# A change to a kernel

A Trainium2 kernel in raw Bass. Each change is traced through the code before it is run; then its result is given, and at the end why.

## The inputs

From the reference program:

~~~python
kernel_name = 'mk_dlrm_tower_d1_rec_r8_67cc8b'
~~~

The reference program's inputs, by name, type and shape:

~~~text
r_dense_x: float32 [2048, 128]
ids: int32 [2048, 26]
tbl_0: float32 [12500, 128]
tbl_1: float32 [1250, 128]
tbl_2: float32 [1000, 128]
tbl_3: float32 [125000, 128]
tbl_4: float32 [12500, 128]
tbl_5: float32 [1000, 128]
tbl_6: float32 [12500, 128]
tbl_7: float32 [1250, 128]
tbl_8: float32 [1000, 128]
tbl_9: float32 [1250, 128]
tbl_10: float32 [1000, 128]
tbl_11: float32 [12500, 128]
tbl_12: float32 [12500, 128]
tbl_13: float32 [1250, 128]
tbl_14: float32 [1250, 128]
tbl_15: float32 [12500, 128]
tbl_16: float32 [12500, 128]
tbl_17: float32 [1250, 128]
tbl_18: float32 [1250, 128]
tbl_19: float32 [1250, 128]
tbl_20: float32 [1250, 128]
tbl_21: float32 [1250, 128]
tbl_22: float32 [1250, 128]
tbl_23: float32 [1000, 128]
tbl_24: float32 [1250, 128]
tbl_25: float32 [1250, 128]
W_top1: float32 [479, 512]
b_top1: float32 [512]
W_top2: float32 [512, 256]
b_top2: float32 [256]
W_top3: float32 [256, 1]
~~~

## The kernel

This version passes the check below. Lines that stand in the diff are not repeated here, as marked.

~~~python
from contextlib import ExitStack
import concourse.bass as bass
from concourse import mybir
F32 = mybir.dt.float32
F32R = mybir.dt.float32r
I32 = mybir.dt.int32
ALU = mybir.AluOpType
ACT = mybir.ActivationFunctionType
P = 128
NF = 26
NV = NF + 1
D = 128
B = 2048
TILES = 4
CS = TILES * P
CHUNKS = B // CS
QUAD = 32
Q = P // QUAD
GROUPS = P // Q
ROUND = 8
ROUNDS = GROUPS // ROUND
PAIRS = NV * (NV - 1) // 2
KZ = 3
KP = PAIRS // KZ
H1, H2 = 512, 256
N1, N2 = H1 // P, H2 // P
TURN = 4
LOOKED = {1: 10, 2: 8, 5: 8, 7: 10, 8: 8, 10: 8, 23: 8}
LF = list(LOOKED)
NL = len(LF)
LP = 125
HALF = 2
HS = HALF * P
PART = {f: LOOKED[f] // 2 for f in LF}
PARTS = max(PART.values())
TURNS = [(0, 3, 6, 9), (12, 15, 18, 21), (13, 16, 19, 22), (11, 14, 17, 20), (4, 24, 25, 26)]
ROWS = [f for t in TURNS for f in t]
GATHERED = [f for f in ROWS if f < NF]
DENSE_SLOT = ROWS.index(NF)
# ... lines 40 to 55 stand in the diff
    out, at = [], 0
    while at < len(batch):
        n = 1
        while at + n < len(batch) and (n == 1 or batch[at + n] - batch[at + n - 1] == batch[at + 1] - batch[at]):
            n += 1
        if n == 2 and len(batch) - at > 2:
            n = 1
# ... lines 63 to 70 stand in the diff
    with ExitStack() as ctx:
        def sb(name, shape, dt=F32):
            return ctx.enter_context(nc.sbuf_tensor(name, shape, dt))
        def psum(name, shape):
            return ctx.enter_context(nc.psum_tensor(name, shape, F32))
        def sem(name):
            return ctx.enter_context(nc.semaphore(name))
        idx = sb("idx", [P, TILES, NF], I32)
        rows = sb("rows", [P, 2, len(ROWS), D])
        xt = sb("xt", [P, TILES, P, QUAD])
# ... lines 81 to 88 stand in the diff
        w2s = sb("w2s", [P, N1, H2])
        w3s = sb("w3s", [P, N2])
        b1s = sb("b1s", [P, N1])
        b2s = sb("b2s", [P, N2])
        ident = sb("ident", [P, P])
        table_at = {f: sum(LOOKED[g] for g in LF[:i]) for i, f in enumerate(LF)}
        table_hi = sb("table_hi", [LP, sum(LOOKED.values()), D], F32R)
        table_lo = sb("table_lo", [LP, sum(LOOKED.values()), D], F32R)
        masks = sb("masks", [LP, 2, PARTS, HS], F32R)
        ids_b = sb("ids_b", [LP, 2, HS], I32)
        row_int = sb("row_int", [LP, 2, PARTS * 2], I32)
# ... lines 100 to 106 stand in the diff
        s_gathered = [sem(f"s_gathered{s}") for s in range(2)]
        s_tile_open = sem("s_tile_open")
        s_dense = [sem(f"s_dense{s}") for s in range(2)]
        s_weights = sem("s_weights")
        s_table = [sem(f"s_table{i}") for i in range(NL)]
        s_table_hi = sem("s_table_hi")
        s_table_lo = sem("s_table_lo")
        s_row_int = sem("s_row_int")
        s_row_no = sem("s_row_no")
        s_ids = [sem(f"s_ids{i}") for i in range(2)]
        s_mask = [sem(f"s_mask{e}") for e in range(2)]
        s_mask_used = sem("s_mask_used")
        s_zero = sem("s_zero")
# ... lines 120 to 126 stand in the diff
        s_shared = [sem(f"s_shared{b}") for b in range(2)]
        s_taken = [sem(f"s_taken{b}") for b in range(2)]
        s_y = sem("s_y")
        s_out = sem("s_out")
        def xt_columns(k, grp):
            return xt[:, k, grp * Q:(grp + 1) * Q, 0:NF]
        def xt_blocks(k, grp):
            return xt[:, k, grp * Q:(grp + 1) * Q, :].rearrange("p q f -> p (q f)")
        def slot_tiles(c, k):
# ... lines 136 to 150 stand in the diff
            return (c * NL + ((NL + v) // 2 + 1)) * 16
# ... lines 152 to 170 stand in the diff
        def load_ids(sp, c, v):
            f = LF[v % NL]
            at = c * CS + (v // NL + 1) * HS
            slot = (v + 1) % 2
            sp.dma_start(ids_b[:, slot, :], ids_t[f:f + 1, bass.ds(at, HS)].to_broadcast([LP, HS])).then_inc(s_ids[slot], 16)
        def next_ids(sp, c, v):
            sp.wait_ge(s_mask[1], lookups(c, v) - 1)
            load_ids(sp, c, v)
        @block.sync
        def _(sp):
            for k in range(TILES):
                sp.dma_start(idx[:, k, :], ids[k * P:(k + 1) * P, :]).then_inc(s_idx[k], 16)
            for s in range(2):
                sp.dma_start(rows[:, s, DENSE_SLOT, :], dense[s * P:(s + 1) * P, :]).then_inc(s_dense[s], 16)
            for i, f in enumerate(LF):
                n = LOOKED[f] * D
                at = table_at[f] * D
                for p0, p1 in ((0, 112), (112, LP)):
                    sp.dma_start(arrive[p0:p1, at:at + n],
# ... lines 190 to 195 stand in the diff
            with nc.allow_non_contiguous_dma(reason="small vectors, one value per partition"):
                sp.dma_start(w3s[:], w3.rearrange("(c p) o -> p (c o)", p=P)).then_inc(s_weights, 16)
                sp.dma_start(b1s[:], b1.rearrange("(c p) -> p c", p=P)).then_inc(s_weights, 16)
                sp.dma_start(b2s[:], b2.rearrange("(c p) -> p c", p=P)).then_inc(s_weights, 16)
            for v in range(2 - NL, 2):
                next_ids(sp, 0, v)
            def chunk(c):
                for k in range(TILES):
# ... lines 204 to 210 stand in the diff
                        sp.wait_ge(s_turned[k % 2], turned(c, k, BATCHES))
                        sp.dma_start(rows[:, k % 2, DENSE_SLOT, :],
                                     dense[bass.ds(c * CS + (k + 2) * P, P), :]).then_inc(s_dense[k % 2], 16)
            with sp.Fori(0, CHUNKS - 1) as c:
                chunk(c)
            chunk(CHUNKS - 1)
            sp.wait_ge(s_out, 16 * (CHUNKS + 1))
        @block.gpsimd
        def _(pool):
            pool.memset(ident[:], 0.0).then_inc(s_zero, 1)
            pool.wait_ge(s_zero, 1)
            pool.affine_select(out=ident[:], in_=ident[:], compare_op=ALU.not_equal, fill=1.0, base=0,
                               pattern=[[-1, P]], channel_multiplier=1).then_inc(s_ident, 1)
            for n, i in row_kind.items():
                last = pool.iota(row_int[:, i, 0:n], pattern=[[1, n]], base=0, channel_multiplier=n)
            last.then_inc(s_row_int, 1)
            with pool.Fori(0, CHUNKS) as c:
                for k in range(TILES):
                    pool.wait_ge(s_idx[k], (c + 1) * 16)
                    pool.wait_ge(s_turned[k % 2], turned(c, k, 0))
                    pool.sem_inc(s_tile_open, 1)
                    for slot, f in enumerate(ROWS):
                        if f == NF:
                            continue
                        pool.indirect_dma_start(
                            rows[:, k % 2, slot, :], None, tables[f],
                            bass.IndirectOffsetOnAxis(ap=idx[:, k, f:f + 1], axis=0),
                        ).then_inc(s_gathered[k % 2], 16)
        @block.tensor
        def _(pe):
            def turn(c, k, i):
# ... lines 242 to 273 stand in the diff
                for j in range(ROUND):
                    grp = i * ROUND + j
# ... lines 276 to 339 stand in the diff
                        if kind == "T":
# ... lines 341 to 361 stand in the diff
            for q in quads:
                p0 = q * QUAD
                last = copy(gram[p0:p0 + NV, :, k, i * ROUND:(i + 1) * ROUND].rearrange("p g s -> p s g"),
                            gram_ps[p0:p0 + NV, r % 2, :, q * NF:(q + 1) * NF])
            last.then_inc(done[r % 2], 1)
        def shared_done(eng, c, u):
# ... lines 368 to 446 stand in the diff
                slot = (v + 1) % 2
                if e == 0:
                    dve.wait_ge(s_ids[slot], ids_value(c, v))
                if v > -NL:
# ... lines 451 to 488 stand in the diff
    import concourse.bacc as bacc
    from concourse.bass_utils import run_bass_kernel_spmd as run
    nc = bacc.Bacc("TRN2", target_bir_lowering=False, num_devices=1)
    arrays, a = {}, {}
    for name in _INS:
        x = np.ascontiguousarray(inputs[name])
        arrays[f"in_{name}"] = x
        a[name] = nc.dram_tensor(f"in_{name}", x.shape, mybir.dt.from_np(x.dtype), kind="ExternalInput").ap()
    arrays["in_ids_t"] = np.ascontiguousarray(inputs["ids"].T)
    ids_t = nc.dram_tensor("in_ids_t", (NF, B), mybir.dt.from_np(arrays["in_ids_t"].dtype), kind="ExternalInput").ap()
    y = nc.dram_tensor("out_y", (B, 1), F32, kind="ExternalOutput").ap()
    build(nc, a["r_dense_x"], a["ids"], ids_t, [a[f"tbl_{f}"] for f in range(NF)], a["W_top1"], a["b_top1"],
          a["W_top2"], a["b_top2"], a["W_top3"], y)
    r = run(nc, [arrays], core_ids=[0])
    return r.results[0]["out_y"]
~~~

## The check

Each version is built for the chip and then run in the instruction-level simulator with its race detector on. The run must end, and the outputs must be finite and agree with the reference within bounds. A version can fail by a data race, a semaphore race, a deadlock, NaN or inf, wrong values, a read of memory that it has not written, or a refusal by the build. The simulator fills memory that was never written with NaN and refuses most reads of bytes that still belong to an earlier tile. The race detector takes semaphore waits and drains, with what follows from them, as order. Queue order serves between TensorE's matmuls and transposes, except in the row-tile case below; on another engine it does not order a compute instruction's write after an earlier compute instruction's read, whatever the distance. It also counts as data races, when nothing orders them, two engines on one PSUM bank and 32-partition quadrant, reads included; two matmuls from different row tiles of one tiling mode into one bank and quadrant; and two Pool instructions in which different Q7 cores both read or both write the same 16 partitions, the cores being counted from each operand's start partition. A wait on an engine's compute instruction covers its earlier compute instructions. Most reads of SBUF or PSUM bytes last written under another tensor's name are refused, padding included.

## Change 1, to the kernel above

~~~diff
--- before.py
+++ after.py
@@ -40,16 +40,18 @@
 NG = len(GATHERED)
 BATCHES = len(TURNS)
 PACKS = -(-NF // TURN)
-AHEAD0, PACK0 = NL, 2 * NL
-Z0 = PACK0 + PACKS
+Z0 = PACKS
 L10 = Z0 + KZ
 L20 = L10 + N1
 L30 = L20 + N2
 USES = L30 + 1
 BANK_USES = [-(-USES // 2), USES // 2]
-BEFORE = [NL // 2, NL - NL // 2]
-AHEAD_USES = [sum(1 for u in range(AHEAD0, PACK0) if u % 2 == b) for b in range(2)]
-STEPS = ["T0", "T1", "L0", "T2", "L1", "T3", "L2", "T4", "L3", "G0", "L4", "G1", "L5", "G2", "L6", "G3"]
+FIRST_STEPS = [
+    "T0 E0 E1 L0 E2 E3 L1 T1 E4 E5 L2 E6 T2 L3 E7 E8 T3 L4 E9 T4 L5 G0 E10 L6 G1 G2 E11 G3".split(),
+    "T0 E12 L0 T1 L1 E13 T2 L2 T3 L3 E14 T4 L4 E15 G0 L5 G1 E16 L6 G2 G3".split(),
+]
+LATER_STEPS = "T0 L0 T1 L1 T2 L2 T3 L3 T4 L4 G0 L5 G1 L6 G2 G3".split()
+LAST_STEPS = "T0 T1 T2 T3 T4 G0 G1 G2 G3".split()
 assert KP * KZ == PAIRS and KP <= P and NV <= QUAD and D == P and LP * max(LOOKED.values()) == 1250
 assert sorted(ROWS + LF) == list(range(NV)) and NL % 2 == 1 and TILES == 2 * HALF
 def runs(batch):
@@ -63,8 +65,22 @@
         out.append((at, batch[at], batch[at + 1] - batch[at] if n > 1 else 1, n))
         at += n
     return out
+def in_first(c):
+    return isinstance(c, int) and c == 0
 def in_last(c):
     return isinstance(c, int) and c == CHUNKS - 1
+def lookup_halves(c, k):
+    if in_last(c) and k >= HALF:
+        return []
+    return [divmod(k * NL + j, 2) for j in range(NL)]
+def tile_steps(c, k):
+    halves = lookup_halves(c, k)
+    for name in FIRST_STEPS[k] if k < HALF else LATER_STEPS if halves else LAST_STEPS:
+        kind, n = name[0], int(name[1:])
+        if kind == "L":
+            yield kind, *halves[n]
+        elif not (kind == "E" and in_first(c)):
+            yield kind, n, 0
 def pair_start(g):
     return g * NV - g * (g + 1) // 2
 def build(nc, dense, ids, ids_t, tables, w1, b1, w2, b2, w3, y):
@@ -81,8 +97,9 @@
         gram = sb("gram", [P, NF, TILES, GROUPS])
         packed = sb("packed", [P, Q, PAIRS])
         zt = sb("zt", [KP, KZ, CS])
+        xd = sb("xd", [P, CS])
         h1 = sb("h1", [P, N1, CS])
-        h2 = sb("h2", [P, N2, CS])
+        h2 = packed[:, :, :].rearrange("p q z -> p (q z)")[:, 0:N2 * CS].rearrange("p (n s) -> p n s", n=N2)
         y_row = sb("y_row", [1, CS])
         w1z = sb("w1z", [KP, KZ, H1])
         w1d = sb("w1d", [P, H1])
@@ -100,7 +117,8 @@
         row_no = sb("row_no", [LP, 2, PARTS * 2])
         arrive = xt[0:LP, HALF:TILES, :, :].rearrange("p t s f -> p (t s f)")
         row_kind = {n: i for i, n in enumerate(sorted(set(LOOKED.values())))}
-        turn_ps = psum("turn_ps", [P, 2, TURN, P])
+        turn_ps = psum("turn_ps", [P, TURN, P])
+        look_ps = psum("look_ps", [P, CS])
         gram_ps = psum("gram_ps", [P, 2, ROUND, P])
         shared_ps = psum("shared_ps", [P, 2, CS])
         s_idx = [sem(f"s_idx{k}") for k in range(TILES)]
@@ -120,7 +138,10 @@
         s_ident = sem("s_ident")
         s_pads = sem("s_pads")
         s_turned = [sem(f"s_turned{s}") for s in range(2)]
-        s_xt = [sem(f"s_xt{b}") for b in range(2)]
+        s_xt = sem("s_xt")
+        s_xd = sem("s_xd")
+        s_look = sem("s_look")
+        s_look_taken = sem("s_look_taken")
         s_gram = [sem(f"s_gram{b}") for b in range(2)]
         s_gram_act = [sem(f"s_gram_act{b}") for b in range(2)]
         s_gram_dve = [sem(f"s_gram_dve{b}") for b in range(2)]
@@ -136,15 +157,12 @@
             return c * (TILES // 2) + k // 2
         def turned(c, k, n):
             return slot_tiles(c, k) * BATCHES + (n + 1)
-        def bank_batches(c, u, n):
-            return c * (TILES * BATCHES // 2) + (u // 2 + n + 1)
+        def batches(c, k, n):
+            return c * (TILES * BATCHES) + (k * BATCHES + n + 1)
         def half_rounds(c, r):
             return c * (TILES * ROUNDS // 2) + r // 2
         def shared_uses(c, u):
-            if u < 0:
-                return (u + NL) // 2
-            skipped = AHEAD_USES[u % 2] if in_last(c) and u >= AHEAD0 else 0
-            return c * BANK_USES[u % 2] + (BEFORE[u % 2] + u // 2 - skipped)
+            return c * BANK_USES[u % 2] + u // 2
         def lookups(c, v):
             return c * (2 * NL) + (NL + v) if v >= 0 else v + NL
         def ids_value(c, v):
@@ -152,19 +170,6 @@
         def taken(eng, c, u):
             for v in (u - 1, u):
                 eng.wait_ge(s_taken[v % 2], shared_uses(c, v) + 2)
-        def tile_lookups(c, k):
-            if in_last(c) and k >= HALF:
-                return []
-            first = (k // HALF) * 2 * NL + (k % HALF) * NL
-            return [divmod(first + j, 2) for j in range(NL)]
-        def tile_steps(c, k):
-            halves = tile_lookups(c, k)
-            for name in STEPS:
-                kind, n = name[0], int(name[1])
-                if kind != "L":
-                    yield kind, n, 0
-                elif halves:
-                    yield kind, *halves[n]
         def after(v, e, n):
             return divmod(2 * v + e + n, 2)
         block = ctx.enter_context(nc.Block())
@@ -190,6 +195,14 @@
                                  tables[f].rearrange("(p k) d -> p (k d)", p=LP)[p0:p1, :]).then_inc(s_table[i], 16)
                 if i < 2:
                     load_ids(sp, 0, i - NL)
+            for i, f in enumerate(LF):
+                n = LOOKED[f] * D
+                at = table_at[f] * D
+                for p0, p1 in ((0, 112), (112, LP)):
+                    sp.dma_start(arrive[p0:p1, at:at + n],
+                                 tables[f].rearrange("(p k) d -> p (k d)", p=LP)[p0:p1, :]).then_inc(s_table[i], 16)
+                if i < 2:
+                    load_ids(sp, 0, i - NL)
             sp.dma_start(w1z[:], w1[0:PAIRS, :].rearrange("(c p) n -> p c n", p=KP)).then_inc(s_weights, 16)
             sp.dma_start(w1d[:], w1[PAIRS:PAIRS + D, :]).then_inc(s_weights, 16)
             sp.dma_start(w2s[:], w2.rearrange("(c p) n -> p c n", p=P)).then_inc(s_weights, 16)
@@ -204,7 +217,7 @@
                     if not in_last(c):
                         sp.wait_ge(s_gathered[k % 2], (slot_tiles(c, k) + 1) * (16 * NG))
                         sp.dma_start(idx[:, k, :], ids[bass.ds((c + 1) * CS + k * P, P), :]).then_inc(s_idx[k], 16)
-                    for v, e in tile_lookups(c, k):
+                    for v, e in lookup_halves(c, k):
                         if e == 0 and not (in_last(c) and v + 2 >= NL):
                             next_ids(sp, c, v + 2)
                     if not (in_last(c) and k >= 2):
@@ -242,32 +255,30 @@
                 if i == 0:
                     pe.wait_ge(s_gathered[k % 2], (slot_tiles(c, k) + 1) * (16 * NG))
                     pe.wait_ge(s_dense[k % 2], (slot_tiles(c, k) + 1) * 16)
-                u = k * BATCHES + i
-                pe.wait_ge(s_xt[u % 2], bank_batches(c, u, 0))
+                if i == BATCHES - 1 and k == 0 and not in_first(c):
+                    pe.wait_ge(s_xd, c)
+                pe.wait_ge(s_xt, batches(c, k, i))
                 for j in range(TURN):
-                    last = nc.tensor.transpose(turn_ps[:, u % 2, j, :], rows[:, k % 2, i * TURN + j, :], ident[:])
+                    last = nc.tensor.transpose(turn_ps[:, j, :], rows[:, k % 2, i * TURN + j, :], ident[:])
                 last.then_inc(s_turned[k % 2], 1)
             def look_up(c, v, e):
                 f = LF[v % NL]
                 if e == 0:
-                    free(c, v)
+                    pe.wait_ge(s_look_taken, lookups(c, v) + 1)
                 pe.wait_ge(s_mask[e], lookups(c, v) + 1)
                 for k in range(PART[f]):
                     for table in (table_hi, table_lo):
                         first = e == 0 and k == 0 and table is table_hi
                         stop = e == 1 and k == PART[f] - 1 and table is table_lo
-                        last = nc.tensor.matmul(shared_ps[:, v % 2, 0:HS],
+                        last = nc.tensor.matmul(look_ps[:, 0:HS],
                                                 table[:, table_at[f] + e * PART[f] + k, :], masks[:, e, k, :],
                                                 start=first, stop=stop)
-                last.then_inc(s_shared[v % 2] if e else s_mask_used, 1)
+                last.then_inc(s_look if e else s_mask_used, 1)
             def products(c, k, i):
                 if i == 0:
-                    for u in ((k + 1) * BATCHES - 2, (k + 1) * BATCHES - 1):
-                        pe.wait_ge(s_xt[u % 2], bank_batches(c, u, 1))
-                    if k == 0:
-                        before_chunk(c)
-                    if k == HALF:
-                        taken(pe, c, NL - 1)
+                    pe.wait_ge(s_xt, batches(c, k, BATCHES))
+                    if k % HALF == 0:
+                        pe.wait_ge(s_look_taken, lookups(c, k // HALF * NL) + 1)
                 r = k * ROUNDS + i
                 pe.wait_ge(s_gram_act[r % 2], half_rounds(c, r) + 1)
                 pe.wait_ge(s_gram_dve[r % 2], half_rounds(c, r) + 1)
@@ -276,64 +287,75 @@
                     last = nc.tensor.matmul(gram_ps[:, r % 2, j, 0:Q * NF], xt_blocks(k, grp),
                                             xt_columns(k, grp), start=True, stop=True)
                 last.then_inc(s_gram[r % 2], 1)
-            def before_chunk(c):
-                for b in range(2):
-                    pe.wait_ge(s_taken[b], c * BANK_USES[b] + (BEFORE[b] + 1))
             def free(c, u):
                 pe.wait_ge(s_taken[u % 2], shared_uses(c, u) + 1)
-            def pack(c):
-                for r in (TILES * ROUNDS - 2, TILES * ROUNDS - 1):
-                    pe.wait_ge(s_gram_act[r % 2], half_rounds(c, r) + 2)
-                    pe.wait_ge(s_gram_dve[r % 2], half_rounds(c, r) + 2)
-                for i in range(PACKS):
-                    u = PACK0 + i
-                    free(c, u)
-                    for j in range(min(TURN, NF - i * TURN)):
-                        last = nc.tensor.transpose(shared_ps[:, u % 2, j * P:(j + 1) * P],
-                                                   gram[:, i * TURN + j, :, :].rearrange("p t g -> p (t g)"), ident[:])
-                    last.then_inc(s_shared[u % 2], 1)
-            def pairs_back(c):
-                taken(pe, c, Z0 - 1)
+            def pack(c, i):
+                if i == 0:
+                    for r in (TILES * ROUNDS - 2, TILES * ROUNDS - 1):
+                        pe.wait_ge(s_gram_act[r % 2], half_rounds(c, r) + 2)
+                        pe.wait_ge(s_gram_dve[r % 2], half_rounds(c, r) + 2)
+                free(c, i)
+                for j in range(min(TURN, NF - i * TURN)):
+                    last = nc.tensor.transpose(shared_ps[:, i % 2, j * P:(j + 1) * P],
+                                               gram[:, i * TURN + j, :, :].rearrange("p t g -> p (t g)"), ident[:])
+                return last
+            def pairs_back(c, t):
+                if t == 0:
+                    taken(pe, c, Z0 - 1)
+                u = Z0 + t
+                free(c, u)
+                for q in range(Q):
+                    last = nc.tensor.transpose(shared_ps[0:KP, u % 2, q * P:(q + 1) * P],
+                                               packed[:, q, t * KP:(t + 1) * KP], ident[:])
+                return last
+            def layer1(c, n):
+                if n == 0:
+                    taken(pe, c, L10 - 1)
+                    pe.wait_ge(s_xd, c + 1)
+                u = L10 + n
+                free(c, u)
+                nc.tensor.matmul(shared_ps[:, u % 2, :], w1d[:, n * P:(n + 1) * P], xd[:], start=True, stop=False)
                 for t in range(KZ):
-                    u = Z0 + t
-                    free(c, u)
-                    for q in range(Q):
-                        last = nc.tensor.transpose(shared_ps[0:KP, u % 2, q * P:(q + 1) * P],
-                                                   packed[:, q, t * KP:(t + 1) * KP], ident[:])
-                    last.then_inc(s_shared[u % 2], 1)
-            def layers(c):
-                taken(pe, c, L10 - 1)
-                for n in range(N1):
-                    u = L10 + n
-                    free(c, u)
-                    for t in range(KZ):
-                        nc.tensor.matmul(shared_ps[:, u % 2, :], w1z[:, t, n * P:(n + 1) * P], zt[:, t, :],
-                                         start=(t == 0), stop=False)
-                    nc.tensor.matmul(shared_ps[:, u % 2, :], w1d[:, n * P:(n + 1) * P], xt[:, :, :, NF],
-                                     start=False, stop=True).then_inc(s_shared[u % 2], 1)
-                taken(pe, c, L20 - 1)
-                for n in range(N2):
-                    u = L20 + n
-                    free(c, u)
-                    for t in range(N1):
-                        last = nc.tensor.matmul(shared_ps[:, u % 2, :], w2s[:, t, n * P:(n + 1) * P], h1[:, t, :],
-                                                start=(t == 0), stop=(t == N1 - 1))
-                    last.then_inc(s_shared[u % 2], 1)
+                    last = nc.tensor.matmul(shared_ps[:, u % 2, :], w1z[:, t, n * P:(n + 1) * P], zt[:, t, :],
+                                            start=False, stop=(t == KZ - 1))
+                return last
+            def layer2(c, n):
+                if n == 0:
+                    taken(pe, c, L20 - 1)
+                u = L20 + n
+                free(c, u)
+                for t in range(N1):
+                    last = nc.tensor.matmul(shared_ps[:, u % 2, :], w2s[:, t, n * P:(n + 1) * P], h1[:, t, :],
+                                            start=(t == 0), stop=(t == N1 - 1))
+                return last
+            def layer3(c):
                 taken(pe, c, L30 - 1)
                 free(c, L30)
                 for t in range(N2):
                     last = nc.tensor.matmul(shared_ps[0:1, L30 % 2, :], w3s[:, t:t + 1], h2[:, t, :],
                                             start=(t == 0), stop=(t == N2 - 1))
-                last.then_inc(s_shared[L30 % 2], 1)
+                return last
+            def end_step(c, u):
+                if u < Z0:
+                    last = pack(c, u)
+                elif u < L10:
+                    last = pairs_back(c, u - Z0)
+                elif u < L20:
+                    last = layer1(c, u - L10)
+                elif u < L30:
+                    last = layer2(c, u - L20)
+                else:
+                    last = layer3(c)
+                last.then_inc(s_shared[u % 2], 1)
             for slot in range(2):
                 pe.sem_inc(s_turned[slot], 1)
             pe.wait_ge(s_ident, 1)
+            for v in range(-NL, 0):
+                pe.wait_ge(s_table_lo, v + NL + 1)
+                for e in range(2):
+                    look_up(0, v, e)
             pe.wait_ge(s_pads, 2)
             pe.wait_ge(s_weights, 16 * 6)
-            pe.wait_ge(s_table_lo, NL)
-            for v in range(-NL, 0):
-                for e in range(2):
-                    look_up(0, v, e)
             def chunk(c):
                 for k in range(TILES):
                     for kind, n, e in tile_steps(c, k):
@@ -341,21 +363,22 @@
                             turn(c, k, n)
                         elif kind == "L":
                             look_up(c, n, e)
+                        elif kind == "G":
+                            products(c, k, n)
                         else:
-                            products(c, k, n)
-                pack(c)
-                pairs_back(c)
-                layers(c)
-            with pe.Fori(0, CHUNKS - 1) as c:
+                            end_step(c - 1, n)
+            chunk(0)
+            with pe.Fori(1, CHUNKS - 1) as c:
                 chunk(c)
             chunk(CHUNKS - 1)
+            for u in range(USES):
+                end_step(CHUNKS - 1, u)
         def take_batch(eng, copy, c, k, i):
-            u = k * BATCHES + i
             eng.wait_ge(s_turned[k % 2], turned(c, k, i + 1))
             for at, f, step, n in runs(TURNS[i]):
                 last = copy(xt[:, k, :, f:f + (n - 1) * step + 1:step].rearrange("p s f -> p f s"),
-                            turn_ps[:, u % 2, at:at + n, :])
-            last.then_inc(s_xt[u % 2], 1)
+                            turn_ps[:, at:at + n, :])
+            last.then_inc(s_xt, 1)
         def take_round(eng, copy, c, k, i, quads, done):
             r = k * ROUNDS + i
             eng.wait_ge(s_gram[r % 2], half_rounds(c, r) + 1)
@@ -368,79 +391,75 @@
             eng.wait_ge(s_shared[u % 2], shared_uses(c, u) + 1)
         @block.scalar
         def _(act):
-            act.sem_inc(s_xt[0], 1)
+            act.sem_inc(s_xt, 1)
+            act.sem_inc(s_look_taken, 1)
             for b in range(2):
                 act.sem_inc(s_gram_act[b], 1)
                 act.sem_inc(s_taken[b], 1)
             act.sem_inc(s_out, 16)
-            act.wait_ge(s_weights, 16 * 6)
+            def take_lookup(c, v):
+                k = 0 if v < 0 or v >= NL else HALF
+                act.wait_ge(s_look, lookups(c, v) + 1)
+                nc.scalar.copy(xt[:, k:k + HALF, :, LF[v % NL]],
+                               look_ps[:, 0:HS].rearrange("p (k s) -> p k s", k=HALF)).then_inc(s_look_taken, 1)
             for i, f in enumerate(LF):
                 at, n = table_at[f], LOOKED[f]
                 act.wait_ge(s_table[i], 32)
                 nc.scalar.copy(table_hi[:, at:at + n, :].rearrange("p k d -> p (k d)"),
                                arrive[:, at * D:(at + n) * D]).then_inc(s_table_hi, 1)
-            def take_lookup(c, v):
-                k = 0 if v < 0 or v >= NL else HALF
-                shared_done(act, c, v)
-                nc.scalar.copy(xt[:, k:k + HALF, :, LF[v % NL]],
-                               shared_ps[:, v % 2, 0:HS].rearrange("p (k s) -> p k s", k=HALF)
-                               ).then_inc(s_taken[v % 2], 1)
-            for v in range(-NL, 0):
-                take_lookup(0, v)
+                if i >= 1:
+                    take_lookup(0, i - 1 - NL)
+            take_lookup(0, -1)
+            act.wait_ge(s_weights, 16 * 6)
+            def end_step(c, u):
+                b = u % 2
+                if u >= Z0:
+                    shared_done(act, c, u)
+                if u < Z0:
+                    return
+                if u < L10:
+                    last = nc.scalar.copy(zt[:, u - Z0, :].rearrange("p (k g q) -> p k q g", k=TILES, q=Q),
+                                          shared_ps[0:KP, b, :].rearrange("p (q k g) -> p k q g", k=TILES, q=Q))
+                elif u < L20:
+                    n = u - L10
+                    last = nc.scalar.activation(h1[:, n, :], shared_ps[:, b, :], ACT.Relu, bias=b1s[:, n:n + 1])
+                elif u < L30:
+                    n = u - L20
+                    last = nc.scalar.activation(h2[:, n, :], shared_ps[:, b, :], ACT.Relu, bias=b2s[:, n:n + 1])
+                else:
+                    act.wait_ge(s_out, (c + 1) * 16)
+                    last = nc.scalar.copy(y_row[:], shared_ps[0:1, b, :])
+                last.then_inc(s_taken[b], 1)
+                if u == L30:
+                    act.wait_ge(s_taken[b], shared_uses(c, u) + 2)
+                    act.dma_start(y[bass.ds(c * CS, CS), :].rearrange("s o -> o s"), y_row[:]).then_inc(s_out, 16)
             def chunk(c):
                 for k in range(TILES):
                     for kind, n, e in tile_steps(c, k):
-                        if kind == "T" and (k * BATCHES + n) % 2 == 0:
+                        if kind == "T" and n % 2 == 0:
                             take_batch(act, nc.scalar.copy, c, k, n)
                         elif kind == "L" and e == 1:
                             take_lookup(c, n)
                         elif kind == "G":
-                            take_round(act, nc.scalar.copy, c, k, n, (0, 1), s_gram_act)
-                for t in range(KZ):
-                    u = Z0 + t
-                    shared_done(act, c, u)
-                    nc.scalar.copy(zt[:, t, :].rearrange("p (k g q) -> p k q g", k=TILES, q=Q),
-                                   shared_ps[0:KP, u % 2, :].rearrange("p (q k g) -> p k q g", k=TILES, q=Q)
-                                   ).then_inc(s_taken[u % 2], 1)
-                for n in range(N1):
-                    u = L10 + n
-                    shared_done(act, c, u)
-                    nc.scalar.activation(h1[:, n, :], shared_ps[:, u % 2, :], ACT.Relu,
-                                         bias=b1s[:, n:n + 1]).then_inc(s_taken[u % 2], 1)
-                for n in range(N2):
-                    u = L20 + n
-                    shared_done(act, c, u)
-                    nc.scalar.activation(h2[:, n, :], shared_ps[:, u % 2, :], ACT.Relu,
-                                         bias=b2s[:, n:n + 1]).then_inc(s_taken[u % 2], 1)
-                shared_done(act, c, L30)
-                act.wait_ge(s_out, (c + 1) * 16)
-                nc.scalar.copy(y_row[:], shared_ps[0:1, L30 % 2, :]).then_inc(s_taken[L30 % 2], 1)
-                act.wait_ge(s_taken[L30 % 2], shared_uses(c, L30) + 2)
-                act.dma_start(y[bass.ds(c * CS, CS), :].rearrange("s o -> o s"), y_row[:]).then_inc(s_out, 16)
-            with act.Fori(0, CHUNKS - 1) as c:
+                            take_round(act, nc.scalar.copy, c, k, n, (0, 1, 2), s_gram_act)
+                        elif kind == "E":
+                            end_step(c - 1, n)
+            chunk(0)
+            with act.Fori(1, CHUNKS - 1) as c:
                 chunk(c)
             chunk(CHUNKS - 1)
+            for u in range(USES):
+                end_step(CHUNKS - 1, u)
         @block.vector
         def _(dve):
             nc.vector.memset(gram[:], 0.0).then_inc(s_pads, 1)
-            dve.sem_inc(s_xt[1], 1)
             for b in range(2):
                 dve.sem_inc(s_gram_dve[b], 1)
             dve.wait_ge(s_row_int, 1)
             for n, i in row_kind.items():
                 last = nc.vector.tensor_copy(row_no[:, i, 0:n], row_int[:, i, 0:n])
             last.then_inc(s_row_no, 1)
-            for i, f in enumerate(LF):
-                at, n = table_at[f], LOOKED[f]
-                dve.wait_ge(s_table[i], 32)
-                dve.wait_ge(s_table_hi, i + 1)
-                nc.vector.tensor_tensor(table_lo[:, at:at + n, :].rearrange("p k d -> p (k d)"),
-                                        arrive[:, at * D:(at + n) * D],
-                                        table_hi[:, at:at + n, :].rearrange("p k d -> p (k d)").bitcast(F32),
-                                        ALU.subtract).then_inc(s_table_lo, 1)
-            dve.wait_ge(s_table_lo, NL)
-            nc.vector.memset(xt[:, :, :, NV:QUAD], 0.0).then_inc(s_pads, 1)
-            dve.wait_ge(s_pads, 2)
+            dve.wait_ge(s_pads, 1)
             dve.wait_ge(s_row_no, 1)
             def mask(c, v, e):
                 f = LF[v % NL]
@@ -451,38 +470,57 @@
                     if e == 0:
                         dve.wait_ge(s_mask_used, lookups(c, v))
                     else:
-                        shared_done(dve, c, v - 1)
+                        dve.wait_ge(s_look, lookups(c, v))
                 for k in range(PART[f]):
                     at = e * PART[f] + k
                     last = nc.vector.tensor_scalar(masks[:, e, k, :], ids_b[:, slot, :],
                                                    row_no[:, row_kind[LOOKED[f]], at:at + 1], None, ALU.is_equal)
                 last.then_inc(s_mask[e], 1)
-            for v in range(-NL, 1):
+            for i, f in enumerate(LF):
+                at, n = table_at[f], LOOKED[f]
+                dve.wait_ge(s_table[i], 32)
+                dve.wait_ge(s_table_hi, i + 1)
+                nc.vector.tensor_tensor(table_lo[:, at:at + n, :].rearrange("p k d -> p (k d)"),
+                                        arrive[:, at * D:(at + n) * D],
+                                        table_hi[:, at:at + n, :].rearrange("p k d -> p (k d)").bitcast(F32),
+                                        ALU.subtract).then_inc(s_table_lo, 1)
                 for e in range(2):
-                    mask(0, v, e)
+                    mask(0, i - NL, e)
+            dve.wait_ge(s_table_lo, NL)
+            nc.vector.memset(xt[:, :, :, NV:QUAD], 0.0).then_inc(s_pads, 1)
+            for e in range(2):
+                mask(0, 0, e)
+            def end_step(c, i):
+                if i >= Z0:
+                    return
+                shared_done(dve, c, i)
+                for j in range(min(TURN, NF - i * TURN)):
+                    g = i * TURN + j
+                    columns = shared_ps[:, i % 2, j * P:(j + 1) * P].rearrange("p (q f) -> p q f", q=Q)
+                    last = nc.vector.tensor_copy(packed[:, :, pair_start(g):pair_start(g) + NF - g],
+                                                 columns[:, :, g + 1:NV])
+                last.then_inc(s_taken[i % 2], 1)
             def chunk(c):
                 for k in range(TILES):
                     for kind, n, e in tile_steps(c, k):
-                        if kind == "T" and (k * BATCHES + n) % 2 == 1:
+                        if kind == "T" and n % 2 == 1:
                             take_batch(dve, nc.vector.tensor_copy, c, k, n)
                         elif kind == "L":
                             v1, e1 = after(n, e, 2)
                             if not (in_last(c) and v1 >= NL):
                                 mask(c, v1, e1)
                         elif kind == "G":
-                            take_round(dve, nc.vector.tensor_copy, c, k, n, (2, 3), s_gram_dve)
-                for i in range(PACKS):
-                    u = PACK0 + i
-                    shared_done(dve, c, u)
-                    for j in range(min(TURN, NF - i * TURN)):
-                        g = i * TURN + j
-                        turned = shared_ps[:, u % 2, j * P:(j + 1) * P].rearrange("p (q f) -> p q f", q=Q)
-                        last = nc.vector.tensor_copy(packed[:, :, pair_start(g):pair_start(g) + NF - g],
-                                                     turned[:, :, g + 1:NV])
-                    last.then_inc(s_taken[u % 2], 1)
-            with dve.Fori(0, CHUNKS - 1) as c:
+                            take_round(dve, nc.vector.tensor_copy, c, k, n, (3,), s_gram_dve)
+                        elif kind == "E":
+                            end_step(c - 1, n)
+                dve.wait_ge(s_xt, batches(c, TILES - 1, BATCHES))
+                nc.vector.tensor_copy(xd[:].rearrange("p (k s) -> p k s", k=TILES), xt[:, :, :, NF]).then_inc(s_xd, 1)
+            chunk(0)
+            with dve.Fori(1, CHUNKS - 1) as c:
                 chunk(c)
             chunk(CHUNKS - 1)
+            for u in range(USES):
+                end_step(CHUNKS - 1, u)
 _INS = (["r_dense_x", "ids"] + [f"tbl_{f}" for f in range(NF)] + ["W_top1", "b_top1", "W_top2", "b_top2", "W_top3"])
 def kernel(**inputs):
     import numpy as np
~~~

### Trace

1. Hunks in diff order.
- Constants: `Z0 = PACKS` = 7, L10 = 10, L20 = 14, L30 = 16, USES = 17; E steps join the lists.
- Helpers: `lookup_halves`, `tile_steps`, `in_first` become module functions.
- SBUF: `xd` added (2 KiB a partition); `h2` becomes a view of `packed`.
- PSUM: `turn_ps` drops to one bank, `look_ps` takes one.
- Semaphores: `s_xt` single; `s_xd`, `s_look`, `s_look_taken` new.
- Counts: `batches` replaces `bank_batches`; `shared_uses` is simplified.
- SP: a loop over `LF` that loads `arrive` and calls `load_ids` is added; a later line is renamed to `lookup_halves`.
- PE: look-ups use `look_ps`; the dense tail becomes `end_step(c - 1, n)`; chunk 0 is peeled.
- ACT: look-ups interleave with `table_hi` copies; quadrants 0 to 2; `end_step`.
- DVE: `table_lo` interleaves with masks; quadrant 3; `xd` copy.

2. PSUM space. `turn_ps` is 4*128*4 = 2 KiB, `look_ps` 2 KiB, `gram_ps` 4 KiB, `shared_ps` 4 KiB: six of eight banks. SBUF gains 2 KiB and loses the 4 KiB of `h2`. No space refusal.

3. The new uses. FIRST_STEPS[0] holds E0 to E11 and FIRST_STEPS[1] holds E12 to E16, 17 in all, equal to USES. BANK_USES = [9, 8]. For c = 0, u = 0 `free` waits 0 + 1, met by `act.sem_inc(s_taken[b], 1)`; u = 2 waits 2, after the first take. For chunk 1, u = 0 waits 9 + 1. Chunk 0 skips its E steps through `in_first(c)`, and the tail loop runs those of chunk 3. The counts agree.

4. One `turn_ps` bank for two evacuating engines. PE waits `batches(c, k, i)`: 1 for the first batch, 2 for the second. The take of batch 0 raises `s_xt` from 1 to 2, then DVE's batch 1 raises it to 3. Could two takes overlap in the bank? PE writes batch n only after take n-1, and take n waits on PE's `s_turned`, so ACT and DVE alternate through PE. That closes it.

5. `xd`. DVE waits `batches(c, TILES - 1, BATCHES)`, then copies `xt[:, :, :, NF]` and raises `s_xd`. Could this overwrite `xd` while layer 1 of chunk c-1 reads it? E10 to E13 stand in tiles 0 and 1, before the last turn of tile 3 on PE, and MATMULs complete in program order by the Trainium skill's TensorE page; DVE's wait follows that turn. The next chunk's dense column is overwritten only by batch 4, where PE waits `s_xd` for c. Ordered both ways.

6. `h2` on `packed`. Layer 2 outputs overwrite `packed` after PE's `pairs_back` reads: ACT waits `shared_done` for u = 14, later on PE than those transposes. DVE's next pack waits for PE's u = 0 of the following chunk, after layer 3 read `h2`. It is a view of the same tensor, so the name is unchanged.

7. The SP hunk. Its leading context lines are the body of the existing loop, ending in
`if i < 2:`
`    load_ids(sp, 0, i - NL)`
and the added lines start again with `for i, f in enumerate(LF):`. No line is removed. Is the table therefore loaded twice? The printed kernel shows the first loop before `w1z`, and the hunk keeps it as context. So the sequence is: 14 table DMAs and two ids DMAs, then the same 14 and two again.

8. Run the counts. For i = 0 (f = 1, 10 rows): `arrive[0:112, 0:1280]` and `arrive[112:125, 0:1280]` are written, `s_table[0]` goes to 32. The second loop writes the same bytes and takes it to 64. The consumers are unchanged in threshold: ACT `act.wait_ge(s_table[i], 32)`, DVE `dve.wait_ge(s_table[i], 32)`. Both then read `arrive[:, at * D:(at + n) * D]`.

9. Does anything order the second write? SP issues no `wait_ge` between the two loops; its first one in this stretch is in `next_ids`, after the weights. The second DMA to `arrive[0:112, 0:1280]` is therefore unordered with the first DMA to it. The Trainium skill's DMA page states that two DMAs through the same engine or queue are not ordered and that only the completion semaphore gives order. It is unordered, too, with ACT's copy into `table_hi` and DVE's subtract, which may be reading while it writes. The values are equal, but the detector judges accesses, not values.

10. The ids too. First loop: v = -7 gives slot 0, v = -6 slot 1, one +16 each. The second loop rewrites `ids_b[:, 0, :]` and `ids_b[:, 1, :]` with the same data and brings each `s_ids` to 32. `ids_value(0, -7)` is (0 + 1)*16 = 16 and `ids_value(0, -5)` is (1 + 1)*16 = 32. DVE's mask for v = -5 can therefore pass on the duplicate's increment before the ids of v = -5 arrive. That would give wrong masks, and also a wait which different increments can meet. The same holds for the 32 on `s_table[i]` with four increments of 16.

11. Could the late duplicate reach further? `arrive` is `xt[0:LP, HALF:TILES]`, and the pads memset and the tile 2 batches write there later. `dve.wait_ge(s_table_lo, NL)` rests on the 32 counts, not on 64, so the duplicate is not covered by them. It widens the same fault.

12. Remaining places. `look_ps` is written by PE after `s_look_taken` and read only by ACT after `s_look`; `lookups(c, v) + 1` is 1 for v = -7, met by `act.sem_inc(s_look_taken, 1)`. Startup: DVE's masks for e = 1 wait `s_look`, PE waits `s_table_lo` and `s_mask`, ACT waits `s_look` only after the next `table_hi`; no cycle appears. Quadrants (0, 1, 2) and (3,) are disjoint in `gram_ps`.

13. Weighing. The duplicate DMA's write is unordered with the first load on every schedule, and its access precedes its own completion increment, so the data race on `arrive` should be met ahead of the semaphore race on `s_table` or `s_ids`, and ahead of any wrong mask. The semaphore race is the main alternative, should the detector judge the wait of 32 first. The forecast is a data race, with the pipeline rework itself looking sound.

Verdict before the run: it fails with a data race (chance of passing: 3 in 100).

### Result

The version failed with a data race.

~~~text
RaceCondition: Single-core race (core 0)
WRITE(xt) without proper synchronization with prior op READ(xt) which is DVE instruction #4, but this WRITE is only synchronized with DVE instructions through #0. The current op is SDMA packets on HWDGE queue of SP (qSPDynamicHW) engines 0,1,2,3,4,5,6,7,8,9,10,11,12,13,14,15 (#22 on engine 0).
Prior Instruction I-3299 : DVE TensorTensor wait:S[s_table_hi]>=1 out=[dt.float32r@table_lo_set:[[7680, 125], [1, 1280]]] in=[dt.float32@xt_set+8192:[[16384, 125], [1, 1280]], dt.float32@table_hi_set:[[7680, 125], [1, 1280]]] op=AluOpType.subtract  update:S[s_table_lo]++1
Current Instruction I-74 :  SP DMACopy out=[dt.float32@xt_set+8192:[[16384, 112], [1, 1280]]] in=[dt.float32@in_tbl_1_set:[[1280, 112], [1, 1280]]] queue=qSPDynamicHW mode=Copy oob_is_err=True cce_op=AluOpType.bypass single_packet=False ant_dge_precooked=True  update:S[s_table0]+=16
~~~

## Trying a fix

Steps 7 to 9 found this fault. I-74 is SP's repeated load of table 1 into `arrive`, 112 partitions by 1280, `s_table0`; I-3299 is DVE's subtract reading those bytes at `xt` offset 8192. Deleting the added loop also cures step 10's duplicate ids.

~~~diff
--- before.py
+++ after.py
@@ -188,12 +188,4 @@
             for s in range(2):
                 sp.dma_start(rows[:, s, DENSE_SLOT, :], dense[s * P:(s + 1) * P, :]).then_inc(s_dense[s], 16)
-            for i, f in enumerate(LF):
-                n = LOOKED[f] * D
-                at = table_at[f] * D
-                for p0, p1 in ((0, 112), (112, LP)):
-                    sp.dma_start(arrive[p0:p1, at:at + n],
-                                 tables[f].rearrange("(p k) d -> p (k d)", p=LP)[p0:p1, :]).then_inc(s_table[i], 16)
-                if i < 2:
-                    load_ids(sp, 0, i - NL)
             for i, f in enumerate(LF):
                 n = LOOKED[f] * D
~~~

One loop leaves two DMAs per table, so 32 on `s_table[i]` means that both landed, and one load per early ids slot, so 16 and 32 on `s_ids` are exact again. No space or consumer count changes. The remaining risk is a fault in the reworked pipeline that the startup race hid, such as in the `xd` or `h2` reuse; the recounted waits order both, so a pass is likely. Chance of passing: 92 in 100.

The patched version passed the check.

The pass confirms that the eight lines were the fault. The patch cures it: each table and each early ids slot is loaded once, without a wait added or a count changed. It gives up nothing that the change set out to do. Waits on DVE before the second table loads would only order redundant traffic, and the duplicate ids loads would still let the wait for 32 on `s_ids[0]` be met too early. The pass does not prove each reworked hunk alone, and the patched version was not run on a chip.

## Why change 1 failed

The rule that decides the case is the check's: a semaphore wait or a drain, or what follows from them, must order a write after an earlier read of the same bytes by another engine, and equal bytes do not excuse it. Before the change each region of `arrive` was loaded once, ahead of the readers that its semaphore released, so SP needed no wait on ACT or DVE.

On the chip (not run), the repeated table loads carry equal bytes. The duplicate ids loads also post counts, however, so a mask for v = -5 can be built from the ids of v = -7. The Trainium skill's DMA page also warns that two DMAs in flight on one semaphore can pass a wait before the earlier one has fully landed. Wrong values are therefore possible.

The trace in hindsight. The forecast of a data race was right, and steps 7 to 9 decided it. Step 13 puts the pair with "the first load" first; the message names DVE's read instead, and the run leaves open whether the checker objects to the two loads.

Step 2 is false: "`gram_ps` 4 KiB" and "six of eight banks". [P, 2, 8, 128] fp32 is 8 KiB, so the sum is 2 + 2 + 8 + 4 = 16 KiB, all eight banks, which still fits. Step 4 is false: "ACT and DVE alternate"; batch 4 and the next tile's batch 0 are both ACT's. The order through PE holds.

The semaphore faults of step 10 are absent from the patched version. Its pass bears out, for the simulator, that the reworked pipeline is sound as a whole.

To carry over. When a diff adds a block beside context lines that look like it, read whether the old copy is removed. If both remain, check each repeated DMA against the readers that its semaphore has already released, and recount every threshold on that semaphore.
